# Four-layer network of routed feed-forward and attention blocks over 2,048 tokens

A Trainium2 kernel in Tile, and a series of changes to it. Each change is traced through the code, then its result is given.

The kernel keeps the 2,048 tokens as sixteen residual tiles in SBUF and runs four layers, each with feed-forward and attention steps that add into those tiles. In `attn2`, 32 heads of width 8 are handled in units of half the heads of one batch: `first` finds a row extreme of the scores, `turn` transposes it and sends it by DMA into a spare row of `qm`, and `second` recomputes the scores with that row term and exponentiates them. Because `scale["q"]` is negative, `ps` in `second` holds the row maximum minus the score; `AF.Relu` clamps masked entries, `AF.Exp` with `scale=-1.0` gives the weights, and `causal` zeroes the masked ones. `values`, `divide` and `finish` multiply by the values, divide by the row sums and apply the output projection, each issued a few loop steps later. The eight PSUM banks are split among tags, and semaphores generated from tile accesses order the engines.

## The inputs

The reference program's inputs, by name, type and shape:

~~~text
L0_attn_hidden_states: float32 [8, 256, 256]
L0_attn_Wq: float32 [2048, 256]
L0_attn_Wk: float32 [2048, 256]
L0_attn_Wv: float32 [4096, 256]
L0_attn_Wo: float32 [256, 4096]
L0_attn_Wq_conv: float32 [2048, 128, 4]
L0_attn_bq_conv: float32 [2048]
L0_attn_Wk_conv: float32 [2048, 128, 4]
L0_attn_bk_conv: float32 [2048]
L0_attn_Wg: float32 [16, 256]
L0_attn_bg: float32 [16]
L0_attn_Wb: float32 [16, 256]
L0_attn_bb: float32 [16]
L0_ffn_gate_w: float32 [256, 7]
L0_ffn_expert_bias: float32 [7]
L0_ffn_shared_w1: float32 [1, 256, 256]
L0_ffn_shared_w2: float32 [1, 128, 256]
L0_ffn_routed_w1: float32 [7, 256, 256]
L0_ffn_routed_w2: float32 [7, 128, 256]
L1_attn_w_qkv: float32 [768, 256]
L1_attn_w_swiglu: float32 [2048, 256]
L1_attn_w_out: float32 [256, 1024]
L1_ffn_gate_w: float32 [8, 256]
L1_ffn_w1: float32 [8, 176, 256]
L1_ffn_w2: float32 [8, 176, 256]
L1_ffn_w3: float32 [8, 256, 176]
L1_ffn_sw1: float32 [352, 256]
L1_ffn_sw2: float32 [352, 256]
L1_ffn_sw3: float32 [256, 352]
L2_attn_wq: float32 [256, 256]
L2_attn_bq: float32 [256]
L2_attn_wk: float32 [256, 256]
L2_attn_bk: float32 [256]
L2_attn_wv: float32 [256, 256]
L2_attn_bv: float32 [256]
L2_attn_wo: float32 [256, 256]
L2_attn_bo: float32 [256]
L2_ffn_Wsh_up: float32 [2, 256, 128]
L2_ffn_Wsh_down: float32 [2, 128, 256]
L2_ffn_Wrt_up: float32 [16, 256, 128]
L2_ffn_Wrt_down: float32 [16, 128, 256]
L2_ffn_W_router: float32 [256, 16]
L3_attn_Wq: float32 [16, 256]
L3_attn_Wk: float32 [16, 256]
L3_attn_Wog: float32 [256, 256]
L3_attn_Wig: float32 [256, 256]
L3_attn_g_weight: float32 [256]
L3_ffn_W_router: float32 [8, 256]
L3_ffn_W_sgate: float32 [1, 256]
L3_ffn_Ws_gate_up: float32 [256, 1408]
L3_ffn_Ws_down: float32 [704, 256]
L3_ffn_We_gate_up: float32 [8, 256, 352]
L3_ffn_We_down: float32 [8, 176, 256]
~~~

## The kernel

This version passes the check below. Parts that the changes do not touch are left out, as marked.

~~~python
from contextlib import ExitStack
import numpy as np
import concourse.bass as bass
import concourse.tile as tile
from concourse import mybir
from concourse._compat import with_exitstack
F32 = mybir.dt.float32
I32 = mybir.dt.int32
AF = mybir.ActivationFunctionType
ALU = mybir.AluOpType
AX = mybir.AxisListType
PSUM = bass.MemoryType.PSUM
DRAM = bass.MemoryType.DRAM
P = 128
B, S, D = 8, 256, 256
T = B * S
NT = T // P
NB = T // 512
KD2 = D // P
CAP = T // 7
NEG = -1.0e30
TILES = {e: (2 * T + e * (P - 1)) // P for e in (8, 16)}
def _constants():
# ... lines 24 to 41 left out
    for e in (8, 16):
        c[f"keep{e}"] = np.broadcast_to(np.tile(np.arange(NT) > 0, e), (P, e * NT))
        c[f"slot{e}"] = np.broadcast_to(np.repeat(np.arange(TILES[e]), e), (P, TILES[e] * e))
    for e in (7, 8, 16):
        c[f"prio{e}"] = np.broadcast_to(np.tile(e - np.arange(e), NT), (P, NT * e))
# ... lines 47 to 51 left out
_CONST, _AT = _constants()
def _kmaj(w):
    return np.ascontiguousarray(w.reshape(KD2, P, -1).transpose(1, 0, 2))
def _up(mats, rows):
    out = np.zeros((P, rows // P, len(mats), KD2, P), np.float32)
    for m, w in enumerate(mats):
        full = np.zeros((D, rows), np.float32)
        full[:, : w.shape[1]] = w
        out[:, :, m] = full.reshape(KD2, P, rows // P, P).transpose(1, 2, 0, 3)
    return out
def _down(w, rows):
    full = np.zeros((rows, D), np.float32)
    full[: w.shape[0]] = w
    return np.ascontiguousarray(full.reshape(rows // P, P, D).transpose(1, 0, 2))
def _experts(mats):
    w = np.concatenate(mats, 2)
    return np.ascontiguousarray(w.reshape(w.shape[0], KD2, P, -1).transpose(2, 0, 1, 3))
def _experts_down(w, n):
    return np.ascontiguousarray(w.reshape(w.shape[0], n, -1, D).transpose(2, 0, 1, 3))
def _cols(w, n):
    return np.ascontiguousarray(w.reshape(n, P).T)
# ... lines 73 to 126 left out
class Net:
    def __init__(self, ctx, tc, io):
        self.tc, self.nc, self.io = tc, tc.nc, io
        nc = self.nc
        self.const = ctx.enter_context(tc.tile_pool(name="const", bufs=1))
        self.flow = ctx.enter_context(tc.tile_pool(name="flow", bufs=1))
        self.small = ctx.enter_context(tc.tile_pool(name="small", bufs=2))
        self.dram = ctx.enter_context(tc.tile_pool(name="dram", bufs=2, space=DRAM))
        self.psum = None
        self.uid = 0
        self.sent = self.dram.tile([max(TILES.values()) * P, D], F32, tag="sent", name="sent", bufs=1)
        self.back = self.dram.tile([max(TILES.values()) * P, D], F32, tag="back", name="back", bufs=1)
        zero = self.const.tile([P, D], F32, tag="zero", name="zero")
        nc.vector.memset(zero, 0.0)
        for s in range(max(TILES.values())):
            nc.gpsimd.dma_start(self.sent[s * P : (s + 1) * P, :], zero)
        self.x = []
        for i in range(NT):
            t = self.flow.tile([P, D], F32, tag=f"x{i}", name=f"x{i}")
            nc.sync.dma_start(t, io["x"][i * P : (i + 1) * P, :])
            self.x.append(t)
        self.c = {}
        for k in ("ident", "prio7", "prio8", "prio16"):
            self.c[k] = self.constant(self.const, k)
    def constant(self, pool, name):
        lo, hi = _AT[name]
        t = pool.tile([P, hi - lo], F32, tag=f"c_{name}", name=f"c_{name}", bufs=1)
        self.nc.sync.dma_start(t, self.io["const"][:, lo:hi])
        return t
    def load(self, pool, name, parts=1):
        src = self.io[name]
        t = pool.tile(list(src.shape), F32, tag=name, name=name, bufs=1)
        n = src.shape[1]
        step = -(-n // parts)
        for lo in range(0, n, step):
            hi = min(n, lo + step)
            self.nc.sync.dma_start(t[:, lo:hi], src[:, lo:hi])
        return t
    def row(self, pool, name):
        src = self.io[name]
        t = pool.tile([P, src.shape[1]], F32, tag=name, name=name, bufs=1)
        self.nc.sync.dma_start(t, src[0, :].partition_broadcast(P))
        return t
    def bank(self, tag, bufs=2):
        return self.psum.tile([P, 512], F32, tag=tag, name=tag, bufs=bufs)
    def rstd(self, out, var, scale, eps):
        nc = self.nc
        nc.vector.tensor_scalar(out, var, scale, eps, ALU.mult, ALU.add)
        nc.scalar.activation(out, out, AF.Sqrt)
        nc.vector.reciprocal(out, out)
    def to_columns(self, tiles, j):
        nc = self.nc
        hT = self.flow.tile([P, KD2, 512], F32, tag=f"hT{j}", name=f"hT{j}")
        for k in range(KD2):
            ps = self.bank("t")
            for q in range(4):
                nc.tensor.transpose(ps[:, q * P : (q + 1) * P], tiles[q][:, k * P : (k + 1) * P], self.c["ident"])
            (nc.vector.tensor_copy if k == 0 else nc.scalar.copy)(hT[:, k, :], ps)
        return hT
    def normed(self, keep=None):
        nc = self.nc
        out = []
        for j in range(NB):
            mv = self.small.tile([P, 4, 2], F32, tag="mv", name="mv")
            for q in range(4):
                st = self.small.tile([P, 6], F32, tag="st", name="st")
                nc.vector.bn_stats(st, self.x[4 * j + q])
                nc.vector.bn_aggr(mv[:, q, :], st)
            rs = self.small.tile([P, 4], F32, tag="rs", name="rs")
            self.rstd(rs, mv[:, :, 1], 1.0, 1e-5)
            tiles = []
            for q in range(4):
                if keep is None:
                    h = self.small.tile([P, D], F32, tag="h", name="h", bufs=5)
                else:
                    h = keep.tile([P, D], F32, tag=f"h{4 * j + q}", name=f"h{4 * j + q}")
                nc.vector.tensor_scalar(h, self.x[4 * j + q], mv[:, q, 0:1], rs[:, q : q + 1], ALU.subtract, ALU.mult)
                tiles.append(h)
            if keep is None:
                out.append(self.to_columns(tiles, j))
            else:
                out.append(tiles)
        return out
    def logits(self, pool, hT, wr):
# ... lines 211 to 222 left out
        lg = pool.tile([P, NT, n], F32, tag="lg", name="lg")
        nc.vector.tensor_copy(lg, ps[:, : NT * n].rearrange("p (i e) -> p i e", e=n))
        return lg
    def softmax(self, pool, lg, e):
        nc = self.nc
        m = pool.tile([P, NT], F32, tag="r_m", name="r_m")
        nc.vector.tensor_reduce(m, lg, AX.X, ALU.max)
        p = pool.tile([P, NT, e], F32, tag="r_p", name="r_p")
        nc.vector.tensor_tensor(p, lg, m.unsqueeze(2).to_broadcast([P, NT, e]), ALU.subtract)
        nc.scalar.activation(p, p, AF.Exp)
        s = pool.tile([P, NT], F32, tag="r_s", name="r_s")
        nc.vector.tensor_reduce(s, p, AX.X, ALU.add)
        nc.vector.reciprocal(s, s)
        nc.vector.tensor_tensor(p, p, s.unsqueeze(2).to_broadcast([P, NT, e]), ALU.mult)
        return p
    def top2(self, pool, p, e, out):
# ... lines 239 to 243 left out
        for n in range(2):
            m = pool.tile([P, NT], F32, tag="r_m", name="r_m")
            nc.vector.tensor_reduce(m, cur, AX.X, ALU.max)
            eq = pool.tile(full, F32, tag=f"r_eq{n}", name=f"r_eq{n}")
# ... lines 248 to 252 left out
            if n == 0:
                cur = pool.tile(full, F32, tag="r_cur", name="r_cur")
# ... lines 255 to 257 left out
    def rows_of(self, pool, w, n):
        nc = self.nc
        out = []
        for lo in range(0, n * NT, P):
            r = min(P, n * NT - lo)
            ps = self.bank("t")
            nc.tensor.transpose(ps[:r, :P], w[:, lo : lo + r], self.c["ident"])
            t = pool.tile([P, P], F32, tag="r_rows", name="r_rows")
            nc.vector.tensor_copy(t[:r, :], ps[:r, :P])
            out.append((lo, r, t))
        return out
    def by_token(self, rows, n):
        d = self.dram.tile([n * NT, P], F32, tag="wt", name="wt")
        for lo, r, t in rows:
            self.nc.sync.dma_start(d[lo : lo + r, :], t[:r, :])
        return d.rearrange("(e i) t -> e (i t)", i=NT)
    def route(self, pool, lg, e, const):
# ... lines 275 to 279 left out
        wt = pool.tile([P, 2, NT], F32, tag="r_wt", name="r_wt", bufs=1)
        sel = pool.tile([P, 2, NT, e], F32, tag="r_sel", name="r_sel", bufs=1)
        m = pool.tile([P, NT], F32, tag="r_m", name="r_m")
        cur = p
        for k in range(2):
# ... lines 285 to 290 left out
            if k == 0:
                cur = pool.tile(full, F32, tag="r_cur", name="r_cur", bufs=1)
                nc.vector.scalar_tensor_tensor(cur, eq, -2.0, p, ALU.mult, ALU.add)
        both = pool.tile(full, F32, tag="r_both", name="r_both", bufs=1)
# ... lines 295 to 300 left out
        cnt = pool.tile([P, e], F32, tag="r_cnt", name="r_cnt", bufs=1)
        nc.vector.tensor_reduce(cnt, by_e, AX.X, ALU.add)
        over = pool.tile([P, e, 16], F32, tag="r_over", name="r_over", bufs=1)
# ... lines 304 to 306 left out
        tiles = pool.tile([P, e], F32, tag="r_tiles", name="r_tiles", bufs=1)
        nc.vector.tensor_reduce(tiles, over, AX.X, ALU.add)
        end = pool.tile([P, e], F32, tag="r_end", name="r_end", bufs=1)
        nc.vector.tensor_tensor_scan(end, const["ones"][:, :e], tiles, 0.0, ALU.mult, ALU.add)
        add = pool.tile([P, e, NT], F32, tag="r_add", name="r_add", bufs=1)
# ... lines 312 to 314 left out
        at = pool.tile([P, e, NT], F32, tag="r_at", name="r_at", bufs=1)
# ... lines 316 to 318 left out
        pos = pool.tile(full, F32, tag="r_pos", name="r_pos", bufs=1)
# ... lines 320 to 323 left out
        slot_f = pool.tile([P, 2, NT], F32, tag="r_slot_f", name="r_slot_f", bufs=1)
        nc.vector.tensor_reduce(slot_f, sel, AX.X, ALU.add)
        slot = pool.tile([P, 2, NT], I32, tag="r_slot", name="r_slot", bufs=1)
        nc.vector.tensor_copy(slot, slot_f)
        past = pool.tile([1, n, e], F32, tag="r_past", name="r_past", bufs=1)
# ... lines 329 to 334 left out
        which_f = pool.tile([1, n], F32, tag="r_which_f", name="r_which_f", bufs=1)
        nc.vector.tensor_reduce(which_f, past, AX.X, ALU.add)
        nc.vector.tensor_scalar(which_f, which_f, float(e - 1), None, ALU.min)
        which = pool.tile([1, n], I32, tag="r_which", name="r_which", bufs=1)
# ... lines 339 to 341 left out
    def experts(self, pool, rows, hT, lg, e, w, n, width, func, const, shared):
# ... lines 343 to 363 left out
        G = 4
        got, hs, mids, acts, whiches = {}, {}, {}, {}, {}
        def fetch(s):
            if s % G == 0:
                q = min(G, nt - s)
                t = pool.tile([P, G, D], F32, tag="got", name="got", bufs=3)
                nc.sync.dma_start(t[:, :q, :], sent[s * P : (s + q) * P, :].rearrange("(q p) d -> p q d", p=P))
                for u in range(q):
                    got[s + u] = t[:, u, :]
        def turn(s):
            ps = self.bank("t")
            for k in range(KD2):
                nc.tensor.transpose(ps[:, k * P : (k + 1) * P], got[s][:, k * P : (k + 1) * P], self.c["ident"])
            t = pool.tile([P, KD2, P], F32, tag="hs", name="hs", bufs=3)
            nc.vector.tensor_copy(t, ps[:, : KD2 * P].rearrange("p (k t) -> p k t", k=KD2))
            hs[s] = t
# ... lines 380 to 392 left out
        def first(s):
            x = expert_of(s)
            ps = self.bank("up", 4)
            ncol = up.shape[3]
            for k in range(KD2):
                nc.tensor.matmul(
                    ps[:, :ncol], lhsT=hs[s][:, k, :], rhs=up[:, bass.ds(x, 1), k, :], start=(k == 0), stop=(k == KD2 - 1)
                )
            mid = pool.tile([P, width], F32, tag="emid", name="emid", bufs=3)
            if two:
                act = pool.tile([P, width], F32, tag="eact", name="eact", bufs=3)
                nc.scalar.activation(act, ps[:, :width], func)
                nc.vector.tensor_tensor(mid, act, ps[:, width:ncol], ALU.mult)
            else:
                nc.scalar.activation(mid, ps[:, :width], func)
            mids[s] = mid
        def flip(s):
            ps = self.bank("t")
            for c in range(parts):
                nc.tensor.transpose(ps[:r, c * P : (c + 1) * P], mids[s][:, c * r : (c + 1) * r], self.c["ident"])
            t = pool.tile([r, parts, P], F32, tag="midT", name="midT", bufs=3)
            nc.scalar.copy(t, ps[:r, : parts * P].rearrange("p (c t) -> p c t", c=parts))
            acts[s] = t
        def second(s):
            x = whiches[s]
            y = self.bank("y")
            for c in range(parts):
                nc.tensor.matmul(
                    y[:, :D], lhsT=acts[s][:, c, :], rhs=dn[:, bass.ds(x, 1), c, :], start=(c == 0), stop=(c == parts - 1)
                )
            t = pool.tile([P, D], F32, tag="res", name="res", bufs=4)
            nc.vector.tensor_copy(t, y[:, :D])
            nc.sync.dma_start(back[s * P : (s + 1) * P, :], t)
# ... lines 426 to 438 left out
        for i in range(NT):
            for k in range(2):
                t = pool.tile([P, D], F32, tag="mine", name="mine", bufs=6)
# ... lines 442 to 447 left out
                nc.vector.scalar_tensor_tensor(self.x[i], t, wt[:, k, i : i + 1], self.x[i], ALU.mult, ALU.add)
    def glu(self, pool, hT, up, dn, func, weights=None, scale=1.0):
        for j in range(NB):
            self.glu_block(pool, hT[j], j, up, dn, func, weights, scale)
    def glu_block(self, pool, hT, j, up, dn, func, weights, scale, gate=None):
# ... lines 453 to 455 left out
        for c in range(nch):
# ... lines 457 to 462 left out
            mid = pool.tile([P, 512], F32, tag="mid", name="mid", bufs=nch + 4)
# ... lines 464 to 466 left out
            else:
                act = pool.tile([P, 512], F32, tag="act", name="act", bufs=3)
                nc.scalar.activation(act, ps[0], func)
                nc.vector.tensor_tensor(mid, act, ps[1], ALU.mult)
            if ws:
                wb = pool.tile([P, 512], F32, tag="wb", name="wb", bufs=4)
# ... lines 473 to 486 left out
    def of(c):
        out, lo = [], 0
        while lo < P:
            n = (c * P + lo) // width
            if n >= e:
                if shared is not None:
                    out.append((lo, P, shared))
                break
            hi = min(P, (n + 1) * width - c * P)
            out.append((lo, hi, d[n, :]))
            lo = hi
        return out
    return of
def ffn0(net, w, fill=None):
    nc, tc = net.nc, net.tc
    with tc.tile_pool(name="f0", bufs=2, reuse_waits="tile") as pool:
        hT = net.normed()
        E, R = 7, 7 * NT
        lg = net.logits(pool, hT, w["f0_r"])
        nc.vector.tensor_tensor(lg, lg, w["f0_b"].unsqueeze(1).to_broadcast([P, NT, E]), ALU.add)
        aff = pool.tile([P, NT, E], F32, tag="aff", name="aff")
        nc.scalar.activation(aff, lg, AF.Sigmoid)
        score = pool.tile([P, E, NT], F32, tag="score", name="score")
        net.top2(pool, aff, E, score)
        sc = net.rows_of(pool, score.rearrange("p e i -> p (e i)"), E)[0][2][:R, :]
        thr = pool.tile([R, 1], F32, tag="thr", name="thr", bufs=1)
        cand = pool.tile([R, 1], F32, tag="cand", name="cand", bufs=1)
        junk = pool.tile([R, P], F32, tag="junk", name="junk", bufs=1)
        nc.vector.memset(thr, 0.0)
        def total(cnt, m):
            ps = net.bank("t")
            nc.tensor.matmul(ps[:R, 0:1], lhsT=w[m][:R, :R], rhs=cnt, start=True, stop=True)
            return ps[:R, 0:1]
        for bit in range(29, -1, -1):
            nc.vector.tensor_scalar(cand.bitcast(I32), thr.bitcast(I32), 1 << bit, None, ALU.bitwise_or)
            cnt = pool.tile([R, 1], F32, tag="cnt", name="cnt")
            nc.vector.tensor_scalar(junk, sc, cand[:, 0:1], None, ALU.is_ge, ALU.add, accum_out=cnt)
            hit = pool.tile([R, 1], F32, tag="hit", name="hit")
# ... lines 525 to 530 left out
        above = pool.tile([R, P], F32, tag="above", name="above", bufs=1)
        equal = pool.tile([R, P], F32, tag="equal", name="equal", bufs=1)
        n_above = pool.tile([R, 1], F32, tag="n_above", name="n_above", bufs=1)
        n_equal = pool.tile([R, 1], F32, tag="n_equal", name="n_equal", bufs=1)
        nc.vector.tensor_scalar(above, sc, thr[:, 0:1], None, ALU.is_gt, ALU.add, accum_out=n_above)
        nc.vector.tensor_scalar(equal, sc, thr[:, 0:1], None, ALU.is_equal, ALU.add, accum_out=n_equal)
        room = pool.tile([R, 1], F32, tag="room", name="room", bufs=1)
        nc.vector.tensor_scalar(room, total(n_above, "same"), -1.0, float(CAP), ALU.mult, ALU.add)
        before = pool.tile([R, 1], F32, tag="before_n", name="before_n", bufs=1)
        nc.vector.tensor_copy(before, total(n_equal, "before"))
        rank = pool.tile([R, P], F32, tag="rank", name="rank", bufs=1)
# ... lines 542 to 545 left out
        wt = pool.tile([R, P], F32, tag="wt_sb", name="wt_sb", bufs=1)
# ... lines 547 to 549 left out
class ValueOut:
    HK = 16
    def __init__(self, net, keep, pool):
        self.net, self.pool = net, pool
        self.vo = keep.tile([P, self.HK, KD2, D], F32, tag="vo", name="vo", bufs=1)
        self.at = 0
        self.ws = {}
    def fetch(self, h):
        for n in "vo":
            t = self.pool.tile([P, 2, D], F32, tag=f"w{n}", name=f"w{n}", bufs=3)
            self.net.nc.sync.dma_start(t, self.net.io[f"a0_{n}"][h])
            self.ws[n, h] = t
# ... lines 562 to 582 left out
    def rest(self):
        while self.at < KD2 * self.HK:
            self.step()
def attn0(net, vo):
    nc, tc = net.nc, net.tc
    HK = 16
    with tc.tile_pool(name="a0", bufs=2, reuse_waits="tile") as pool:
# ... lines 590 to 594 left out
        gb = pool.tile([32, T], F32, tag="gb", name="gb", bufs=1)
# ... lines 596 to 600 left out
        dec = pool.tile([HK, B, 384], F32, tag="dec", name="dec", bufs=1)
# ... lines 602 to 606 left out
        dd = net.dram.tile([HK, B * 384], F32, tag="dd", name="dd")
# ... lines 608 to 611 left out
        gate = pool.tile([P, NT, 32], F32, tag="gate", name="gate", bufs=1)
        nc.vector.tensor_copy(gate, ps.rearrange("p (i n) -> p i n", n=32))
        pads = []
        for n in range(4):
            t = pool.tile([P, 2, 259], F32, tag=f"pad{n}", name=f"pad{n}", bufs=1)
            nc.gpsimd.memset(t, 0.0)
            pads.append(t)
        def scores(cols, decay):
            atts = []
            for b in range(2):
# ... lines 622 to 628 left out
                att = pool.tile([P, 384], F32, tag="att", name="att", bufs=4)
# ... lines 630 to 632 left out
        def outputs(h, j, atts, v):
            for b in range(2):
                att = atts[b]
                y = net.bank("y").rearrange("p (u d) -> p u d", u=2)
                nc.tensor.matmul(y[:, 0, :], lhsT=att[:, 0:128], rhs=v[:, 2 * b, :], start=True, stop=True)
                nc.tensor.matmul(y[:, 1, :], lhsT=att[:, 128:256], rhs=v[:, 2 * b, :], start=True, stop=False)
                nc.tensor.matmul(y[:, 1, :], lhsT=att[:, 256:384], rhs=v[:, 2 * b + 1, :], start=False, stop=True)
                for u in range(2):
                    i = 4 * j + 2 * b + u
                    nc.vector.scalar_tensor_tensor(
                        net.x[i], y[:, u, :], gate[:, i, HK + h : HK + h + 1], net.x[i], ALU.mult, ALU.add
                    )
        before = None
        for h in range(HK):
            ws = {}
            for n in ("q", "k", "cq", "ck"):
                src = net.io[f"a0_{n}"]
                t = pool.tile(list(src.shape[1:]), F32, tag=f"w{n}", name=f"w{n}")
                nc.sync.dma_start(t, src[h])
                ws[n] = t
            for j in range(NB):
                dbc = pool.tile([P, 768], F32, tag="dbc", name="dbc")
                nc.sync.dma_start(dbc, dd[h, j * 768 : (j + 1) * 768].partition_broadcast(P))
                decay = pool.tile([P, 768], F32, tag="decay", name="decay")
# ... lines 657 to 669 left out
                v = pool.tile([P, 4, 256], F32, tag="v", name="v")
# ... lines 671 to 686 left out
                for n in "qk":
# ... lines 688 to 696 left out
                    t = pool.tile([P, 512], F32, tag=f"{n}T", name=f"{n}T")
# ... lines 698 to 701 left out
def sparse(net, w, n, e, width, func, gated=False):
    nc = net.nc
    with (
        net.tc.tile_pool(name=n, bufs=2, reuse_waits="tile") as pool,
        net.tc.tile_pool(name=f"{n}k", bufs=1, reuse_waits="tile") as keep,
    ):
        const = {k: net.constant(keep, k) for k in ("ones", "below", "steps", f"keep{e}", f"slot{e}")}
        rows = net.normed(keep)
        hT = [net.to_columns(rows[j], j) for j in range(NB)]
        lg = net.logits(pool, hT, w[f"{n}_r"])
        gate = None
        if gated:
            gate = keep.tile([P, NT], F32, tag="sgate", name="sgate")
            nc.scalar.activation(gate, lg[:, :, e], AF.Sigmoid)
            nc.vector.tensor_scalar(gate, gate, 0.5, None, ALU.mult)
        def shared(j):
            net.glu_block(pool, hT[j], j, w[f"{n}_up"], w[f"{n}_dn"], func, None, 0.5, gate)
        net.experts(pool, [t for r in rows for t in r], hT, lg[:, :, :e], e, w, n, width, func, const, shared)
def ffn1(net, w):
    sparse(net, w, "f1", 8, 176, AF.Silu)
def attn1(net):
    nc, tc = net.nc, net.tc
    EPS = 1.1920929e-07
    with tc.tile_pool(name="a1", bufs=2, reuse_waits="tile") as pool:
        wqkv = net.load(pool, "a1_qkv", parts=2)
        up = net.load(pool, "a1_up", parts=4)
        dn = net.load(pool, "a1_dn", parts=2)
        triu = net.constant(pool, "triu")
        ones = net.constant(pool, "ones")
        with tc.tile_pool(name="a1k", bufs=1, reuse_waits="tile") as keep:
            rows = net.normed(keep)
            qkv, rr = [], []
            for j in range(NB):
                ss = pool.tile([P, 4], F32, tag="ss", name="ss")
                scaled = []
                for q in range(4):
                    h, x = rows[j][q], net.x[4 * j + q]
                    nc.gpsimd.tensor_tensor(x, x, h, ALU.add)
                    junk = pool.tile([P, D], F32, tag="junk", name="junk")
                    nc.scalar.activation(junk, h, AF.Square, accum_out=ss[:, q : q + 1])
                net.rstd(ss, ss, 1.0 / D, EPS)
                for q in range(4):
                    h = pool.tile([P, D], F32, tag="hr", name="hr", bufs=5)
                    nc.vector.tensor_scalar(h, rows[j][q], ss[:, q : q + 1], None, ALU.mult)
                    scaled.append(h)
                hT = net.to_columns(scaled, j)
                r = keep.tile([P, 8], F32, tag=f"r{j}", name=f"r{j}")
                for q in range(4):
                    t = keep.tile([P, 768], F32, tag=f"qkv{4 * j + q}", name=f"qkv{4 * j + q}")
# ... lines 751 to 761 left out
                    for n in range(2):
                        junk = pool.tile([P, D], F32, tag="junk", name="junk")
                        nc.scalar.activation(
                            junk, t[:, n * D : (n + 1) * D], AF.Square, accum_out=r[:, 4 * n + q : 4 * n + q + 1]
                        )
                    qkv.append(t)
                net.rstd(r, r, 1.0 / D, EPS)
                nc.vector.tensor_scalar(r[:, 0:4], r[:, 0:4], -1.0, None, ALU.mult)
                rr.append(r)
            yT = []
            for j in range(NB):
                outs = []
                last = None
                for q in range(4):
                    i = 4 * j + q
                    t, r = qkv[i], rr[j]
                    w = pool.tile([P, 2, D], F32, tag="w", name="w", bufs=3)
                    nc.scalar.activation(w[:, 1, :], t[:, D : 2 * D], AF.Exp, scale=r[:, 4 + q : 5 + q])
                    eq = pool.tile([P, D], F32, tag="eq", name="eq")
                    nc.scalar.activation(eq, t[:, 0:D], AF.Exp, scale=r[:, q : q + 1])
                    nc.gpsimd.tensor_tensor(w[:, 0, :], w[:, 1, :], t[:, 2 * D :], ALU.mult)
                    cum = net.bank("up", 4)
                    wf = w.rearrange("p a d -> p (a d)")
                    if i % 2:
                        nc.tensor.matmul(cum, lhsT=ones, rhs=last, start=True, stop=False)
                    nc.tensor.matmul(cum, lhsT=triu, rhs=wf, start=(i % 2 == 0), stop=True)
                    last = wf
                    nc.vector.tensor_scalar(eq, eq, 1.0, None, ALU.add)
                    nc.vector.scalar_tensor_tensor(eq, cum[:, D:], 1e-6, eq, ALU.add, ALU.mult)
                    nc.vector.reciprocal(eq, eq)
                    y = pool.tile([P, D], F32, tag="yv", name="yv", bufs=5)
                    nc.vector.tensor_tensor(y, cum[:, :D], eq, ALU.mult)
                    outs.append(y)
                yT.append(net.to_columns(outs, j))
        with tc.tile_pool(name="a1g", bufs=2, reuse_waits="tile") as mids:
            net.glu(mids, yT, up, dn, AF.Silu)
def ffn2(net, w):
    sparse(net, w, "f2", 16, P, AF.Gelu)
class HeadTiles:
    NH, HD, NC, NA = 32, 8, 4, 12
    LAG = 7
    V = HD + 1
    def __init__(self, net, pool, keep):
        self.net, self.nc, self.pool = net, net.nc, pool
        nc = self.nc
        self.maskneg = net.constant(keep, "maskneg")
        lo, hi = _AT["ones"]
        one = net.io["const"][0:8, lo:hi].unsqueeze(1).to_broadcast([8, 2 * self.NC, P])
        self.sets = []
        for n in range(2):
            t = {}
            for k, shape in (
                ("qs", [P, self.NC, S]),
                ("ks", [P, self.NC, S]),
                ("qm", [P, self.NC, 2, S]),
                ("km", [P, self.NC, 2, S]),
            ):
                t[k] = keep.tile(shape, F32, tag=f"{k}{n}", name=f"{k}{n}")
                nc.gpsimd.memset(t[k], 0.0)
            nc.sync.dma_start(t["ks"].rearrange("r c (h t) -> r (c h) t", h=2)[8:P:16], one)
            self.sets.append(t)
        self.qd = net.dram.tile([256, T], F32, tag="qd", name="qd", bufs=1)
        self.kd = net.dram.tile([256, T], F32, tag="kd", name="kd", bufs=1)
        self.v = []
        for i in range(NT):
            t = keep.tile([P, 32 * self.V + 32], F32, tag=f"v{i}", name=f"v{i}")
            nc.gpsimd.memset(t, 1.0)
            self.v.append(t)
        self.p0, self.p1, self.mx, self.o = {}, {}, {}, {}
    def load(self, b):
        t = self.sets[b % 2]
        for src, whole, masked in ((self.qd, "qs", "qm"), (self.kd, "ks", "km")):
            by = src.rearrange("(c p g r) t -> p g r c t", c=self.NC, p=2, g=4)
            for p in range(2):
                for g in range(4):
                    lo = 32 * g + 16 * p
                    piece = by[p, g][:, :, b * S : (b + 1) * S]
                    self.nc.sync.dma_start(t[whole][lo : lo + 8], piece)
                    self.nc.sync.dma_start(t[masked][lo : lo + 8, :, p, :], piece)
    def first(self, unit, r):
        nc = self.nc
        b, ch = divmod(unit, 2)
        t = self.sets[b % 2]
        if r == 0:
            self.mx[unit] = self.pool.tile([P, 2, 2, 2, 4], F32, tag="mx", name="mx", bufs=3)
        mx = self.mx[unit]
        ps = self.net.bank("a", 3)
        g = r % 4
        rows = slice(32 * g, 32 * g + 32)
        if r < 8:
            n, cc = 2, r // 4
            c = 2 * ch + cc
            nc.tensor.matmul(ps, lhsT=t["qs"][rows, c, P:S], rhs=t["km"][rows, c], start=True, stop=True)
            by = ps.rearrange("q (p k) -> q p k", p=2)
            diag = by[:, :, P:S]
            out = mx[:, 1, cc, :, g]
        else:
            n = 4
            for cc in range(2):
                nc.tensor.matmul(
                    ps[:, cc * S : (cc + 1) * S],
                    lhsT=t["qs"][rows, 2 * ch + cc, 0:P],
                    rhs=t["km"][rows, 2 * ch + cc, :, 0:P],
                    start=True,
                    stop=True,
                )
            by = ps.rearrange("q (p k) -> q p k", p=4)
            diag = by
            out = mx[:, 0, :, :, g].rearrange("q c p -> q (c p)")
        nc.vector.tensor_tensor(diag, diag, self.maskneg.unsqueeze(1).to_broadcast([P, n, P]), ALU.subtract)
        nc.vector.tensor_reduce(out, by, AX.X, ALU.min, negate=True)
    def turn(self, unit):
        nc = self.nc
        b, ch = divmod(unit, 2)
        t = self.sets[b % 2]
        mx = self.mx.pop(unit).rearrange("q u c p g -> q u (c p g)")
        ps = self.net.bank("t")
        for u in range(2):
            nc.tensor.transpose(ps[:16, u * P : (u + 1) * P], mx[:, u, :], self.net.c["ident"])
        nm = self.pool.tile([16, S], F32, tag="nm", name="nm", bufs=3)
        nc.scalar.copy(nm, ps[:16, :S])
        for cc in range(2):
            for p in range(2):
                n = 8 * cc + 4 * p
                nc.sync.dma_start(t["qm"][16 * p + 8 : P : 32, 2 * ch + cc, p, :], nm[n : n + 4, :])
    def second(self, unit, r):
        nc = self.nc
        b, ch = divmod(unit, 2)
        t = self.sets[b % 2]
        ps = self.net.bank("b")
        g = r % 4
        rows = slice(32 * g, 32 * g + 32)
        if r < 4:
            for cc in range(2):
                nc.tensor.matmul(
                    ps[:, cc * S : (cc + 1) * S],
                    lhsT=t["ks"][rows, 2 * ch + cc, P:S],
                    rhs=t["qm"][rows, 2 * ch + cc, :, P:S],
                    start=True,
                    stop=True,
                )
            e = self.pool.tile([P, 4, P], F32, tag="p1", name="p1", bufs=7)
            nc.scalar.activation(ps, ps, AF.Relu)
            nc.scalar.activation(e.rearrange("k n q -> k (n q)"), ps, AF.Exp, scale=-1.0)
            self.causal(e, 4)
            self.p1[unit, g] = e
        else:
            cc = r // 4 - 1
            c = 2 * ch + cc
            nc.tensor.matmul(ps, lhsT=t["ks"][rows, c, 0:P], rhs=t["qm"][rows, c], start=True, stop=True)
            e = self.pool.tile([P, 2, S], F32, tag="p0", name="p0", bufs=9)
            d = ps.rearrange("k (p q) -> k p q", p=2)[:, :, 0:P]
            nc.scalar.activation(d, d, AF.Relu)
            nc.scalar.activation(e.rearrange("k p q -> k (p q)"), ps, AF.Exp, scale=-1.0)
            d = e[:, :, 0:P]
            self.causal(d, 2)
            self.p0[unit, cc, g] = e
    def causal(self, e, n):
        self.nc.gpsimd.affine_select(
            out=e, in_=e, pattern=[[0, n], [1, P]], compare_op=ALU.is_ge, fill=0.0, base=0, channel_multiplier=-1
        )
    def values(self, unit, cc):
        nc = self.nc
        b, ch = divmod(unit, 2)
        c = 2 * ch + cc
        po = self.net.bank("o", 1).rearrange("r (p q) -> r p q", p=2)
        for p in range(2):
            for half in range(2):
                for g in range(4):
                    h = 8 * c + 4 * p + g
                    lhsT = self.v[2 * b + half][:, h * self.V : h * self.V + 32]
                    rows = slice(32 * g, 32 * g + 32)
                    if half == 0:
                        nc.tensor.matmul(po[rows, p, :], lhsT=lhsT, rhs=self.p0[unit, cc, g][:, p, :], start=True, stop=False)
                    else:
                        nc.tensor.matmul(
                            po[rows, p, P:S], lhsT=lhsT, rhs=self.p1[unit, g][:, 2 * cc + p, :], start=False, stop=True
                        )
        oc = self.pool.tile([P, 2, S], F32, tag="oc", name="oc")
        nc.scalar.copy(oc, po)
        return oc
    def divide(self, unit, cc, oc):
        nc = self.nc
        b, ch = divmod(unit, 2)
        c = 2 * ch + cc
        ps = self.net.bank("t")
        for u in range(2):
            for p in range(2):
                n = 2 * u + p
                nc.tensor.transpose(ps[:, n * P : (n + 1) * P], oc[:, p, u * P : (u + 1) * P], self.net.c["ident"])
        if c == 0:
            self.o[b] = self.pool.tile([P, 2, self.NC, 64], F32, tag="o", name="o")
        by = ps.rearrange("q (n d) -> q n d", d=32)
        rs = self.pool.tile([P, 16], F32, tag="rs2", name="rs2")
        nc.vector.reciprocal(rs, by[:, :, self.HD])
        for u in range(2):
            nc.vector.tensor_tensor(
                self.o[b][:, u, c, :].rearrange("q (n d) -> q n d", d=self.HD),
                by[:, 8 * u : 8 * u + 8, 0 : self.HD],
                rs[:, 8 * u : 8 * u + 8].unsqueeze(2).to_broadcast([P, 8, self.HD]),
                ALU.mult,
            )
    def finish(self, b, wo, bo):
        nc, net = self.nc, self.net
        o = self.o.pop(b)
        tp = net.bank("t")
        for u in range(2):
            of = o[:, u].rearrange("q c n -> q (c n)")
            for k in range(KD2):
                n = 2 * u + k
                nc.tensor.transpose(tp[:, n * P : (n + 1) * P], of[:, k * P : (k + 1) * P], net.c["ident"])
        oT = self.pool.tile([P, 2, KD2, P], F32, tag="oT", name="oT")
        nc.scalar.copy(oT.rearrange("r u k q -> r (u k q)"), tp)
        y = net.bank("t").rearrange("q (u d) -> q u d", u=2)
        for u in range(2):
            i = 2 * b + u
            for k in range(KD2):
                nc.tensor.matmul(y[:, u, :], lhsT=oT[:, u, k, :], rhs=wo[:, k, :], start=(k == 0), stop=(k == 1))
            nc.gpsimd.tensor_tensor(net.x[i], net.x[i], bo, ALU.add)
            nc.vector.tensor_tensor(net.x[i], y[:, u, :], net.x[i], ALU.add)
def attn2(net):
    nc, tc = net.nc, net.tc
    with (
        tc.tile_pool(name="a2", bufs=2, reuse_waits="tile") as pool,
        tc.tile_pool(name="a2k", bufs=1, reuse_waits="tile") as keep,
    ):
        ht = HeadTiles(net, pool, keep)
        wt = {n: net.load(keep, f"a2_{n}") for n in "qkvo"}
        bias = {n: net.load(keep, f"a2_b{n}") for n in "qk"}
        bv, bo = net.row(keep, "a2_bv"), net.row(keep, "a2_bo")
        hT = net.normed()
        scale = {"q": -1.0 / float(np.sqrt(np.float32(ht.HD))), "k": 1.0}
        for j in range(NB):
            for n, d in (("q", ht.qd), ("k", ht.kd)):
                for c in range(KD2):
                    cs = slice(c * P, (c + 1) * P)
                    ps = net.bank("a" if n == "q" else "b", 3 if n == "q" else 2)
                    for k in range(KD2):
                        nc.tensor.matmul(ps, lhsT=wt[n][:, k, cs], rhs=hT[j][:, k, :], start=(k == 0), stop=(k == KD2 - 1))
                    t = pool.tile([P, 512], F32, tag="qk", name="qk")
                    nc.vector.tensor_scalar(t, ps, bias[n][:, c : c + 1], scale[n], ALU.add, ALU.mult)
                    nc.sync.dma_start(d[cs, j * 512 : (j + 1) * 512], t)
            if j == 0:
                ht.load(0)
            for q in range(4):
                i = 4 * j + q
                ps = net.bank("t")
                for k in range(KD2):
                    nc.tensor.matmul(
                        ps[:, :D], lhsT=hT[j][:, k, q * P : (q + 1) * P], rhs=wt["v"][:, k, :], start=(k == 0), stop=(k == KD2 - 1)
                    )
                v = ht.v[i][:, : ht.NH * ht.V].rearrange("t (h d) -> t h d", d=ht.V)[:, :, : ht.HD]
                nc.vector.tensor_tensor(
                    v,
                    ps[:, :D].rearrange("t (h d) -> t h d", d=ht.HD),
                    bv.rearrange("t (h d) -> t h d", d=ht.HD),
                    ALU.add,
                )
        na, units = ht.NA, 2 * B
        due = []
        for t in range(units * na + na + ht.LAG + 8):
            if t < units * na:
                if t % (2 * na) == 2 * na - 3 and t // (2 * na) + 1 < B:
                    ht.load(t // (2 * na) + 1)
                ht.first(*divmod(t, na))
            if t % na == 2 and 0 < t // na <= units:
                ht.turn(t // na - 1)
            for at, what in [x for x in due if x[0] == t]:
                what()
            s = t - na - ht.LAG
            if 0 <= s < units * na:
                unit, r = divmod(s, na)
                ht.second(unit, r)
                if r in (7, 11):
                    def later(unit=unit, cc=r // 4 - 1, t=t):
                        oc = ht.values(unit, cc)
                        due.append((t + 4, lambda: ht.divide(unit, cc, oc)))
                        if unit % 2 and cc:
                            due.append((t + 6, lambda: ht.finish(unit // 2, wt["o"], bo)))
                    due.append((t + 3, later))
def ffn3(net, w):
    sparse(net, w, "f3", 8, 176, AF.Silu, gated=True)
def attn3(net):
    nc, tc = net.nc, net.tc
    CH = 32
    NC = S // CH
    with (
        tc.tile_pool(name="a3", bufs=2, reuse_waits="tile") as pool,
        tc.tile_pool(name="a3k", bufs=1, reuse_waits="tile") as keep,
    ):
        wq, wk = net.load(keep, "a3_q"), net.load(keep, "a3_k")
        wog, wig = net.load(keep, "a3_og"), net.load(keep, "a3_ig")
        gw = net.row(keep, "a3_g")
        blk = net.constant(keep, "blk")
        first, later = net.constant(keep, "first"), net.constant(keep, "later")
        rows = net.normed(keep)
        hT = [net.to_columns(rows[j], j) for j in range(NB)]
        full = [P, 2, S]
        q = keep.tile(full, F32, tag="q", name="q")
        k = keep.tile(full, F32, tag="k", name="k")
        for g in range(2):
            for dst, wt in ((q, wq), (k, wk)):
                ps = net.bank("up", 4)
                for r in range(4):
                    b = 4 * g + r
                    for kk in range(KD2):
                        nc.tensor.matmul(
                            ps[32 * r : 32 * r + 32, :S],
                            lhsT=wt[:, kk, :],
                            rhs=hT[b // 2][:, kk, (b % 2) * S : (b % 2 + 1) * S],
                            start=(kk == 0),
                            stop=(kk == KD2 - 1),
                        )
                nc.scalar.activation(dst[:, g, :], ps[:, :S], AF.Silu if dst is q else AF.Sigmoid)
        flat = "p g t -> p (g t)"
        a = keep.tile(full, F32, tag="a", name="a")
        nc.scalar.activation(a, k, AF.Sigmoid, scale=-1.0)
        a1 = keep.tile(full, F32, tag="a1", name="a1")
        nc.gpsimd.tensor_tensor(a1.rearrange(flat), a.rearrange(flat), first, ALU.mult)
        nc.vector.tensor_tensor(a.rearrange(flat), a.rearrange(flat), later, ALU.mult)
        pr = keep.tile(full, F32, tag="pr", name="pr")
        nc.vector.tensor_tensor_scan(
# ... lines 1084 to 1091 left out
        nc.vector.tensor_tensor(
            ku.rearrange(chunks, t=CH),
            k.rearrange(chunks, t=CH),
            pr.rearrange(chunks, t=CH)[:, :, CH - 1 : CH].to_broadcast([P, 2 * NC, CH]),
            ALU.mult,
        )
        kuT = {}
        for g in range(2):
            for u in range(2):
                ps = net.bank("t")
                nc.tensor.transpose(ps[:, :P], ku[:, g, u * P : (u + 1) * P], net.c["ident"])
                t = keep.tile([P, P], F32, tag=f"kuT{g}{u}", name=f"kuT{g}{u}")
                nc.vector.tensor_copy(t, ps[:, :P])
                kuT[g, u] = t
        def tile_of(b, u):
            return rows[b // 2][2 * (b % 2) + u]
        state = {}
        zero = keep.tile([P, D], F32, tag="zero", name="zero")
        nc.gpsimd.memset(zero, 0.0)
        for g in range(2):
            state[g, 0] = zero
            for c in range(NC - 1):
                u, rc = c // 4, slice(32 * (c % 4), 32 * (c % 4) + 32)
                ps = net.bank("up", 4)
                for r in range(4):
                    rs = slice(32 * r, 32 * r + 32)
                    nc.tensor.matmul(
                        ps[rs, :D], lhsT=kuT[g, u][rc, rs], rhs=tile_of(4 * g + r, u)[rc, :], start=True, stop=True
                    )
                s = keep.tile([P, D], F32, tag=f"s{g}{c}", name=f"s{g}{c}")
                if c == 0:
                    nc.vector.tensor_copy(s, ps[:, :D])
                else:
                    end = pr[:, g, c * CH + CH - 1 : c * CH + CH]
                    nc.vector.scalar_tensor_tensor(s, state[g, c], end, ps[:, :D], ALU.mult, ALU.add)
                state[g, c + 1] = s
        o = keep.tile([P, NT, D], F32, tag="o", name="o")
        ss = keep.tile([P, NT], F32, tag="ss", name="ss")
        for b in range(B):
# ... lines 1131 to 1136 left out
            att = pool.tile([P, 2, P], F32, tag="att", name="att")
# ... lines 1138 to 1140 left out
            for u in range(2):
# ... lines 1142 to 1153 left out
                junk = pool.tile([P, D], F32, tag="junk", name="junk")
                nc.scalar.activation(junk, o[:, i, :], AF.Square, accum_out=ss[:, i : i + 1])
        net.rstd(ss, ss, 1.0 / D, 1e-5)
        for i in range(NT):
# ... lines 1158 to 1160 left out
            oT = pool.tile([P, 256], F32, tag="oT", name="oT")
# ... lines 1162 to 1173 left out
            sg = pool.tile([P, D], F32, tag="sg", name="sg")
            nc.scalar.activation(sg, go[:, :D], AF.Silu)
            rm = pool.tile([P, D], F32, tag="rm", name="rm")
# ... lines 1177 to 1179 left out
FFNS, ATTNS = (ffn0, ffn1, ffn2, ffn3), (attn0, attn1, attn2, attn3)
@with_exitstack
def kernel_body(ctx: ExitStack, tc: tile.TileContext, io, out: bass.AP):
    nc = tc.nc
    net = Net(ctx, tc, io)
    for layer in range(4):
        with tc.tile_pool(name=f"l{layer}", bufs=1, reuse_waits="tile") as pool:
# ... lines 1187 to 1197 left out
            with ExitStack() as fused:
                for step in range(3):
                    with tc.tile_pool(name="psum", bufs=2, space=PSUM, reuse_waits="tile") as net.psum:
                        if layer == 0 and step < 2:
                            if step == 0:
                                keep = fused.enter_context(tc.tile_pool(name="a0v", bufs=1, reuse_waits="tile"))
# ... lines 1204 to 1214 left out
def kernel(**inputs):
# ... lines 1216 to 1220 left out
    for name, a in _layout(inputs).items():
        arrays[f"in_{name}_dram"] = a
        io[name] = nc.dram_tensor(f"in_{name}_dram", a.shape, mybir.dt.from_np(a.dtype), kind="ExternalInput").ap()
    out = nc.dram_tensor("out_0_dram", (T, D), F32, kind="ExternalOutput").ap()
# ... lines 1225 to 1229 left out
~~~

## The check

Each version is built for the chip and then run in the instruction-level simulator with its race detector on. The run must end, and the outputs must be finite and agree with the reference within bounds. A version can fail by a data race (a PSUM bank conflict among them), a semaphore race, a deadlock, NaN or inf, wrong values, a read of memory that it has not written, or a refusal by the build. The simulator fills memory that was never written with NaN and refuses most reads of bytes that still belong to an earlier tile. Tile gives a tile its slot at its first write; tiles of one tag take their slots in the order in which the code first writes them, while other ready work may be reordered; a deadlock over slots is found when the kernel is built.

## Change 1, to the kernel above

~~~diff
--- before.py
+++ after.py
@@ -868,8 +868,8 @@
             by = ps.rearrange("q (p k) -> q p k", p=4)
             diag = by
             out = mx[:, 0, :, :, g].rearrange("q c p -> q (c p)")
-        nc.vector.tensor_tensor(diag, diag, self.maskneg.unsqueeze(1).to_broadcast([P, n, P]), ALU.subtract)
-        nc.vector.tensor_reduce(out, by, AX.X, ALU.min, negate=True)
+        nc.vector.tensor_tensor(diag, diag, self.maskneg.unsqueeze(1).to_broadcast([P, n, P]), ALU.add)
+        nc.vector.tensor_reduce(out, by, AX.X, ALU.max, negate=True)
     def turn(self, unit):
         nc = self.nc
         b, ch = divmod(unit, 2)
~~~

In `HeadTiles.first`, the change adds `maskneg` to the diagonal scores instead of subtracting it, and reduces with `ALU.max` instead of `ALU.min`, still negated. Two things are to be checked: whether masked entries, with the sign that `maskneg` now gives them, can never win the reduction into `mx`, and whether the value `turn` copies into `qm` keeps visible scores in `second` on the side that `AF.Relu` leaves untouched.

`scale["q"]` is negative, so `ps` in `first` holds -s, where s is the scaled query-key product. The kernel above pairs `ALU.subtract` with `ALU.min`, which lifts masked entries out of reach, so `maskneg` is hugely negative there. Adding it sinks them towards -1e30, and `ALU.max` never picks them: this place holds. The negated maximum of -s is the row's minimum of s over visible keys.

`turn` sends that minimum into the `qm` row that meets the ones in `ks`, so `second` computes min(s) - s, at most zero for every visible key. In the `p0` branch `AF.Relu` covers only `d`, query columns `0:P`. Columns `P:S` see all 128 keys and enter `AF.Exp` with `scale=-1.0` as exp(s - min(s)). Rounding aside, that exponent is never negative, and nothing caps it; past about 88 it leaves fp32, and the `Exp` over bank `b` writes inf.

In `d` and in `p1`, `AF.Relu` flattens visible scores to weight 1. That second fault is finite and would show only in the output, after the `Exp`.

Verdict: it produces NaN or inf.

Result: the version produced NaN or inf.

~~~text
NonfiniteError: dt.float32@b_13701_set:[[512, 128], [1, 512]]_acted has 159 nonfinite elements, 0.24261474609375%
~~~

## Change 2, to the kernel above

~~~diff
--- before.py
+++ after.py
@@ -799,7 +799,7 @@
     sparse(net, w, "f2", 16, P, AF.Gelu)
 class HeadTiles:
     NH, HD, NC, NA = 32, 8, 4, 12
-    LAG = 7
+    LAG = 6
     V = HD + 1
     def __init__(self, net, pool, keep):
         self.net, self.nc, self.pool = net, net.nc, pool
@@ -888,10 +888,11 @@
         nc = self.nc
         b, ch = divmod(unit, 2)
         t = self.sets[b % 2]
-        ps = self.net.bank("b")
-        g = r % 4
+        ps = self.net.bank("b", 3)
+        half, i = divmod(r, 6)
+        g = 2 * half + i % 2
         rows = slice(32 * g, 32 * g + 32)
-        if r < 4:
+        if i < 2:
             for cc in range(2):
                 nc.tensor.matmul(
                     ps[:, cc * S : (cc + 1) * S],
@@ -906,7 +907,7 @@
             self.causal(e, 4)
             self.p1[unit, g] = e
         else:
-            cc = r // 4 - 1
+            cc = i // 2 - 1
             c = 2 * ch + cc
             nc.tensor.matmul(ps, lhsT=t["ks"][rows, c, 0:P], rhs=t["qm"][rows, c], start=True, stop=True)
             e = self.pool.tile([P, 2, S], F32, tag="p0", name="p0", bufs=9)
@@ -924,7 +925,7 @@
         nc = self.nc
         b, ch = divmod(unit, 2)
         c = 2 * ch + cc
-        po = self.net.bank("o", 1).rearrange("r (p q) -> r p q", p=2)
+        po = self.net.bank("t").rearrange("r (p q) -> r p q", p=2)
         for p in range(2):
             for half in range(2):
                 for g in range(4):
@@ -961,7 +962,7 @@
                 rs[:, 8 * u : 8 * u + 8].unsqueeze(2).to_broadcast([P, 8, self.HD]),
                 ALU.mult,
             )
-    def finish(self, b, wo, bo):
+    def columns(self, b):
         nc, net = self.nc, self.net
         o = self.o.pop(b)
         tp = net.bank("t")
@@ -972,6 +973,9 @@
                 nc.tensor.transpose(tp[:, n * P : (n + 1) * P], of[:, k * P : (k + 1) * P], net.c["ident"])
         oT = self.pool.tile([P, 2, KD2, P], F32, tag="oT", name="oT")
         nc.scalar.copy(oT.rearrange("r u k q -> r (u k q)"), tp)
+        return oT
+    def finish(self, b, oT, wo, bo):
+        nc, net = self.nc, self.net
         y = net.bank("t").rearrange("q (u d) -> q u d", u=2)
         for u in range(2):
             i = 2 * b + u
@@ -995,7 +999,7 @@
             for n, d in (("q", ht.qd), ("k", ht.kd)):
                 for c in range(KD2):
                     cs = slice(c * P, (c + 1) * P)
-                    ps = net.bank("a" if n == "q" else "b", 3 if n == "q" else 2)
+                    ps = net.bank("a" if n == "q" else "b", 3)
                     for k in range(KD2):
                         nc.tensor.matmul(ps, lhsT=wt[n][:, k, cs], rhs=hT[j][:, k, :], start=(k == 0), stop=(k == KD2 - 1))
                     t = pool.tile([P, 512], F32, tag="qk", name="qk")
@@ -1018,27 +1022,33 @@
                     ALU.add,
                 )
         na, units = ht.NA, 2 * B
-        due = []
-        for t in range(units * na + na + ht.LAG + 8):
-            if t < units * na:
-                if t % (2 * na) == 2 * na - 3 and t // (2 * na) + 1 < B:
-                    ht.load(t // (2 * na) + 1)
-                ht.first(*divmod(t, na))
-            if t % na == 2 and 0 < t // na <= units:
-                ht.turn(t // na - 1)
-            for at, what in [x for x in due if x[0] == t]:
-                what()
-            s = t - na - ht.LAG
-            if 0 <= s < units * na:
-                unit, r = divmod(s, na)
-                ht.second(unit, r)
-                if r in (7, 11):
-                    def later(unit=unit, cc=r // 4 - 1, t=t):
-                        oc = ht.values(unit, cc)
-                        due.append((t + 4, lambda: ht.divide(unit, cc, oc)))
-                        if unit % 2 and cc:
-                            due.append((t + 6, lambda: ht.finish(unit // 2, wt["o"], bo)))
-                    due.append((t + 3, later))
+        due = {}
+        def at(t, what):
+            due.setdefault(t, []).append(what)
+        def values(unit, cc, t):
+            oc = ht.values(unit, cc)
+            at(t + 3, lambda: ht.divide(unit, cc, oc))
+            if unit % 2 and cc:
+                at(t + 5, lambda: columns(unit // 2, t + 5))
+        def columns(b, t):
+            oT = ht.columns(b)
+            at(t + 2, lambda: ht.finish(b, oT, wt["o"], bo))
+        with tc.manual_schedule(engines={mybir.EngineType.PE}):
+            for t in range(units * na + na + ht.LAG + 12):
+                if t < units * na:
+                    if t % (2 * na) == 2 * na - 3 and t // (2 * na) + 1 < B:
+                        ht.load(t // (2 * na) + 1)
+                    ht.first(*divmod(t, na))
+                s = t - na - ht.LAG
+                if 0 <= s < units * na:
+                    unit, r = divmod(s, na)
+                    ht.second(unit, r)
+                    if r in (9, 11):
+                        at(t + 3, lambda unit=unit, cc=(r - 9) // 2, t=t: values(unit, cc, t + 3))
+                if t % na == 3 and 0 < t // na <= units:
+                    ht.turn(t // na - 1)
+                for what in due.pop(t, []):
+                    what()
 def ffn3(net, w):
     sparse(net, w, "f3", 8, 176, AF.Silu, gated=True)
 def attn3(net):
~~~

The change pins the tensor engine to program order, reorders `second` by half, sets `LAG` to 6, gives tag `b` a third bank, moves `values` to tag `t`, and splits `columns` from `finish`. Two things are to be checked: whether each `p0`, `p1`, `oc` and `t` slot is released without needing later tensor-engine work, and whether every `p0` and `p1` tile that `values` reads is written by then.

`second` for unit u runs index r at step 12u + 18 + r. Counting from 12u, `values` comes at 30 and 32, `divide` at 33 and 35, and in odd units `columns` at 37 and `finish` at 39. The next unit writes `p1` at 30, 31, 36 and 37: six of 7 slots are held at 31, and `values` at 32 frees four. Its first `p0`, at 32, joins four remaining tiles, five of 9. Both `oc` slots are free before the next `values` at 42. Each `t` bank is emptied by a scalar or vector instruction whose inputs and slot need no later tensor-engine work, so no wait points forward. Banks are 3 + 3 + 2 = 8, and both printed requests for `b` ask for 3.

In `second`, half 0 covers g = 0, 1 and half 1 covers g = 2, 3. All `p1` tiles are written by r = 7, `p0` with `cc` 0 by r = 9 and with `cc` 1 by r = 11. `if r in (9, 11)` with `(r - 9) // 2` queues exactly those, three steps later. The last `finish` falls at step 219 of 222.

Verdict: it passes the check.

Result: the version passed the check.

## Change 3, on top of change 2

This one passes the check and is taken as given; a later change starts from it.

~~~diff
--- before.py
+++ after.py
@@ -799,7 +799,7 @@
     sparse(net, w, "f2", 16, P, AF.Gelu)
 class HeadTiles:
     NH, HD, NC, NA = 32, 8, 4, 12
-    LAG = 6
+    LAG = 7
     V = HD + 1
     def __init__(self, net, pool, keep):
         self.net, self.nc, self.pool = net, net.nc, pool
@@ -846,10 +846,11 @@
             self.mx[unit] = self.pool.tile([P, 2, 2, 2, 4], F32, tag="mx", name="mx", bufs=3)
         mx = self.mx[unit]
         ps = self.net.bank("a", 3)
-        g = r % 4
+        half, i = divmod(r, 6)
+        g = 2 * half + i % 2
         rows = slice(32 * g, 32 * g + 32)
-        if r < 8:
-            n, cc = 2, r // 4
+        if i < 4:
+            n, cc = 2, i // 2
             c = 2 * ch + cc
             nc.tensor.matmul(ps, lhsT=t["qs"][rows, c, P:S], rhs=t["km"][rows, c], start=True, stop=True)
             by = ps.rearrange("q (p k) -> q p k", p=2)
~~~

## Change 4, on top of change 3

~~~diff
--- before.py
+++ after.py
@@ -799,7 +799,7 @@
     sparse(net, w, "f2", 16, P, AF.Gelu)
 class HeadTiles:
     NH, HD, NC, NA = 32, 8, 4, 12
-    LAG = 7
+    LAG = 6
     V = HD + 1
     def __init__(self, net, pool, keep):
         self.net, self.nc, self.pool = net, net.nc, pool
~~~

The change lowers `LAG` from 7 to 6, so that `second` and the work queued after it run one step earlier relative to `first`. Two things are to be checked: whether `turn` is still issued, with its writes to `qm` ordered, ahead of the first `second` of its unit, and whether `turn`, `values`, `divide`, `columns` and `finish` can still share the two `t` banks in the tensor engine's fixed order.

`first` runs unit u at steps 12u to 12u + 11 and fills every `mx` entry: `i < 4` writes `mx[:, 1, cc, :, g]`, the rest write `mx[:, 0, :, :, g]`. `turn` follows at `t % na == 3`, step 12u + 15. With `LAG = 6` the unit's first `second` stands at 12u + 18, still behind `turn` in the program, so the tracked dependency on `qm` makes its matmuls wait for the four DMAs. `load` refills a set at step 24b + 21; the last `second` reading that set stands at 24b + 17.

`values` and its successors are timed from `second`, so they move together. By step modulo 12 the `t` tiles are `columns` 1, `turn` 3, `finish` 3, `values` 6 and 8, `divide` 9 and 11. Their readers are scalar copies into `nm`, `oT` and `oc`, or vector instructions in `divide` and `finish`, all fed by earlier matmuls or transposes. The two `oc` slots are freed at 9 and 11, before the next `values` at 6. Every wait in the fixed order points backwards, and the last `finish`, at step 219, lies inside the 222 steps.

Verdict: it passes the check.

Result: the version passed the check.

## Change 5, to the kernel above

~~~diff
--- before.py
+++ after.py
@@ -901,8 +901,7 @@
                     stop=True,
                 )
             e = self.pool.tile([P, 4, P], F32, tag="p1", name="p1", bufs=7)
-            nc.scalar.activation(ps, ps, AF.Relu)
-            nc.scalar.activation(e.rearrange("k n q -> k (n q)"), ps, AF.Exp, scale=-1.0)
+            nc.scalar.activation(e.rearrange("k n q -> k (n q)"), ps, AF.Exp)
             self.causal(e, 4)
             self.p1[unit, g] = e
         else:
~~~

In the `p1` branch of `second`, the change removes the `AF.Relu` pass over `ps` and the `scale=-1.0` of the `AF.Exp`. Two things are to be checked: whether `ps` reaches `AF.Exp` with the sign that makes the weights a softmax of the scores, and whether the `p1` weights keep the same convention as the `p0` weights that `values` sums with them.

`scale["q"]` is negative, so `first` sees -s, and `ALU.min` with `negate=True` yields max(s) over the visible keys. `turn` places it in `qm`, and the matmul in the `p1` branch leaves max(s) - s in `ps`, zero or more for every visible key. The line `nc.scalar.activation(e.rearrange("k n q -> k (n q)"), ps, AF.Exp)` now exponentiates that directly. Each weight is exp(max(s) - s): 1 for the best key and larger for every worse one, with no cap. The instruction reads all 512 columns, masked keys included, and `self.causal(e, 4)` comes only afterwards. Once a key trails the maximum by more than about 88, the result leaves fp32, and the `Exp` over bank `b` writes inf into the `p1` tile.

The `p0` branch still applies `scale=-1.0` and yields exp(s - max(s)), at most about 1. `values` accumulates both kinds into the same `po[rows, p, P:S]`, the second with `start=False`, so opposite conventions are summed. That is a second fault, but it acts in a later matmul; the inf appears first, at the `Exp`.

Verdict: it produces NaN or inf.

Result: the version produced NaN or inf.

~~~text
NonfiniteError: dt.float32@b_13621_set:[[512, 128], [1, 512]]_acted has 352 nonfinite elements, 0.537109375%
~~~
